# A change to a kernel

A Trainium2 kernel in raw Bass. Each change is traced through the code before it is run; then its result is given, and at the end why.

## The inputs

From the reference program:

~~~python
kernel_name = 'mk_adj_ffn_d1_adj_r2_368e29'
~~~

The reference program's inputs, by name, type and shape:

~~~text
x: float32 [2048, 256]
adj: int32 [2048, 2048]
L0_gnn_W_self: float32 [256, 256]
L0_gnn_b_self: float32 [256]
L0_gnn_W_nb: float32 [256, 256]
L0_gnn_b_nb: float32 [256]
L0_gnn_W_comb: float32 [512, 256]
L0_gnn_b_comb: float32 [256]
L0_ffn_gate_w: float32 [256, 8]
L0_ffn_gate_b: float32 [8]
L0_ffn_w1: float32 [8, 256, 1024]
L0_ffn_b1: float32 [8, 1024]
L0_ffn_w2: float32 [8, 1024, 256]
L0_ffn_b2: float32 [8, 256]
~~~

## The kernel

This version passes the check below. Parts that the changes do not touch are left out, as marked.

~~~python
from contextlib import ExitStack
import concourse.bass as bass
from concourse import mybir
F32 = mybir.dt.float32
F16 = mybir.dt.float16
BF16 = mybir.dt.bfloat16
I32 = mybir.dt.int32
U32 = mybir.dt.uint32
ALU = mybir.AluOpType
ACT = mybir.ActivationFunctionType
AX = mybir.AxisListType.X
RADD = bass.bass_isa.ReduceOp.add
AT = bass.IndirectOffsetOnAxis
P = 128
EPS = 1e-5
TOP_EXP = 15
def wait(eng, sem, value):
    if isinstance(value, int) and value <= 0:
        return
    eng.wait_ge(sem, value)
def gnn_moe_kernel(nc, x, adj, w_self, b_self, w_nb, b_nb, w_comb, b_comb,
                   gate_w, gate_b, w1, b1, w2, b2, out):
    N, D = x.shape
    E, _, I = w1.shape
    KD = D // P
    KI = I // P
    NT = N // P
    HJ = NT // 2
    SLOT_TILES = (2 * N + E * (P - 1)) // P
    BLOCKS = N // P
    ROW = D + 2
    assert NT == 2 * E and BLOCKS * E == P and KD == 2
    hrows = nc.dram_tensor("hrows", [N, ROW], F32, kind="Internal").ap()
    idtab = nc.dram_tensor("idtab", [P, P], I32, kind="Internal").ap()
    idtab_flat = idtab.rearrange("b (s a) -> (b s) a", a=1)
    with ExitStack() as ctx:
        def sb(name, shape, dt):
            return ctx.enter_context(nc.sbuf_tensor(name, shape, dt))
        def psum(name, shape, dt):
            return ctx.enter_context(nc.psum_tensor(name, shape, dt))
        def sem(name):
            return ctx.enter_context(nc.semaphore(name))
# ... lines 43 to 45 left out
        XH = sb("XH", [P, NT, D + 2], F16)
        XL = sb("XL", [P, NT, D], F16)
        adj_rows = sb("adj_rows", [P, 2, N], BF16)
        w_stage = sb("w_stage", [P, 2, KD * I], F32)
        maskT = sb("maskT", [P, 2, NT, P], F16)
        scr1 = W1L[:, E // 2:E].rearrange("p e k i -> p (e k i)").bitcast(F32)
        scr2 = W2S[:, 3 * E // 4:E].rearrange("p e k i -> p (e k i)").bitcast(F32)
# ... lines 53 to 59 left out
        NB = E * KI + 2 * KD
# ... lines 61 to 63 left out
        wn_prod = sb("wn_prod", [P, KD, D], F32)
        bias = sb("bias", [P, D], F32)
        gw = sb("gw", [P, KD, E], F32)
        gb = sb("gb", [P, E], F32)
# ... lines 68 to 72 left out
        before = sb("before", [P, P], BF16)
# ... lines 74 to 166 left out
        XL_flat = XL[:].rearrange("p t d -> p (t d)")
        mt_flat = maskT[:].rearrange("p u j s -> p (u j s)")
        xg = mt_flat[:, 0:4 * ROW].bitcast(F32).rearrange("p (b d) -> p b d", b=2)
        xgT = mt_flat[:, 2080:3104].rearrange("p (b j s) -> p b j s", b=2, j=4)
# ... lines 171 to 174 left out
        bank = [psum(f"bank{i}", [P, 512], F32) for i in range(8)]
        mask_ps = [bank[i][:].bitcast(BF16).rearrange("p (j s) -> p j s", s=P) for i in range(2)]
        agg_ps = [bank[2], bank[3]]
        deg_ps = bank[4][:, 0:1]
# ... lines 179 to 197 left out
        s_setTc = sem("s_setTc")
        s_setP = sem("s_setP")
        s_setPc = sem("s_setPc")
        s_bcols = sem("s_bcols")
        s_bias = sem("s_bias")
        s_b1T = sem("s_b1T")
        s_b1s = sem("s_b1s")
# ... lines 205 to 213 left out
        s_idst = [sem(f"s_idst{u}") for u in range(2)]
        s_tr = [sem("s_trA"), sem("s_trB")]
        s_mask = [sem("s_maskA"), sem("s_maskB")]
        s_agg = sem("s_agg")
        s_deg = sem("s_deg")
        s_rdeg = sem("s_rdeg")
# ... lines 220 to 285 left out
        def stage_w(u):
            return w_stage[:, u].rearrange("p (k i) -> p k i", k=KD if u == 0 else KI)
        def wsplit(u, e):
            if u == 0:
                hi, lo = W1H[:, e], W1L[:, e]
            else:
                hi, lo = W2S[:, e, :, 0:D], W2S[:, e, :, D:2 * D]
            return hi.rearrange("p a k i -> p (a k) i"), lo.rearrange("p a k i -> p (a k) i")
        ROUTE_LAST = NT + 1
        SLOT_LAST = NT + 2
        LAST = NT + 3
        def graph_steps(eng, step):
            for s in range(6):
                step(s, s % 2, s // 2)
            with eng.Fori(0, NT // 2 - 5) as q:
                for u in range(2):
                    step(q * 2 + (6 + u), u, q + 3)
            for s in range(NT - 4, LAST + 1):
                step(s, s % 2, s // 2)
        def is_step(s, lo, hi):
            return not isinstance(s, int) or lo <= s <= hi
        def slot_steps(eng, step, new_round=None, rounds=(SLOT_TILES - 3) // 4, end=SLOT_TILES):
            step(0, 0, 0)
            step(1, 1, 0)
            with eng.Fori(0, rounds) as q:
                if new_round:
                    new_round()
                for j in range(4):
                    step(q * 4 + (2 + j), j % 2, q * 2 + (1 + j // 2), j == 3)
            if new_round:
                new_round()
            for t in range(2 + 4 * rounds, end):
                step(t, t % 2, t // 2)
# ... lines 319 to 321 left out
        def _(sp):
# ... lines 323 to 328 left out
            sp.dma_start(b_rows[E * KI + KD:NB, :], b_nb.rearrange("(k p) -> k p", p=P)).then_inc(s_small, 16)
            sp.dma_start(bias[:], b_comb.partition_broadcast(P)).then_inc(s_small, 16)
            sp.dma_start(gw[:], gate_w.rearrange("(k p) e -> p k e", p=P)).then_inc(s_small, 16)
            sp.dma_start(gb[:], gate_b.partition_broadcast(P)).then_inc(s_small, 16)
            sp.dma_start(b_rows[0:E * KI, :], b1.rearrange("e (c p) -> (e c) p", p=P)).then_inc(s_small, 16)
            def load_w(i, u, k):
                src = w1_t if u == 0 else w2_t
                e = k
                sp.dma_start(stage_w(u), src[bass.ds(e, 1)].rearrange("a p k i -> p (a k) i")).then_inc(s_w[u], 16)
            load_w(0, 0, 0)
            load_w(1, 1, 0)
            def step(s, u, k):
                if isinstance(s, int) and s == NT - 1:
                    sp.wait_ge(s_tr[1], NT)
                    sp.dma_start(b2_all, b2.rearrange("e d -> (e d)").partition_broadcast(P).rearrange("p (e d) -> p e d", e=E)).then_inc(s_b2, 16)
                if is_step(s, 0, NT - 1):
                    wait(sp, s_h, s - 1)
                    wait(sp, s_x1st[u], 16 * k)
                    sp.dma_start(x1[:, u], x_t[bass.ds(s, 1)].rearrange("t p d -> p (t d)")).then_inc(s_x[u], 16)
                if is_step(s, 1, NT - 2):
                    wait(sp, s_wlo, s)
                    load_w(s + 1, 1 - u, k + u)
                if is_step(s, 1, NT):
                    wait(sp, s_x1, s)
                    sp.dma_start(out_t[bass.ds(s - 1, 1)].rearrange("t p d -> p (t d)"), x1[:, 1 - u]).then_inc(s_x1st[1 - u], 16)
                if is_step(s, 2, ROUTE_LAST):
                    wait(sp, s_hlo, s - 1)
                    wait(sp, s_meta, s - 1)
                    sp.dma_start(hrows_t[bass.ds(s - 2, 1)].rearrange("t p d -> p (t d)"), hrow[:, u]).then_inc(s_hst[u], 16)
            graph_steps(sp, step)
            sp.wait_ge(s_whi, NT)
            sp.wait_ge(s_agg, NT)
            sp.wait_ge(s_table, 2)
            def step(t, u, k, last_of_round=False):
                e = sp.value_load(tile_expert[0:1, bass.ds(t, 1)], min_val=0, max_val=E - 1)
                wait(sp, s_mm1[1], t - 1)
                sp.dma_start(w1h_now[:, u], W1H[:, bass.ds(e, 1)].rearrange("p a k i -> p (a k) i")).then_inc(s_wnow[u], 16)
            slot_steps(sp, step)
        @block.gpsimd
        def _(pool):
# ... lines 369 to 374 left out
            def load_adj(s, u):
                pool.dma_start(adj_rows[:, u], adj_t[bass.ds(s, 1)].rearrange("t p j -> p (t j)")).then_inc(s_adj[u], 16)
            load_adj(0, 0)
            load_adj(1, 1)
            for t in (ident_f, ident_b, ident_h):
                pool.affine_select(out=t[:], in_=t[:], compare_op=ALU.not_equal, fill=1.0, base=0,
                                   pattern=[[-1, P]], channel_multiplier=1).then_inc(s_const, 1)
            pool.affine_select(out=before[:], in_=before[:], compare_op=ALU.is_gt, fill=0.0, base=0,
                               pattern=[[1, P]], channel_multiplier=-1).then_inc(s_const, 1)
            pool.memset(ones_b[:], 1.0).then_inc(s_const, 1)
# ... lines 385 to 398 left out
            pool.wait_ge(s_idz, 16)
            pool.wait_ge(s_tr[1], 1)
            load_adj(2, 0)
            pool.wait_ge(s_b1q, 2)
            pool.partition_all_reduce(b1fro[:], b1q[:], P, RADD).then_inc(s_b1f, 1)
            def step(s, u, k):
                if is_step(s, 4, LAST):
                    wait(pool, s_dest, s - 3)
                    pool.nop(nofuse=True)
                    pool.tensor_copy(ids_now[:, u], slot_ids[:, bass.ds((s - 4) * 2, 2)]).then_inc(s_idn, 1)
                    wait(pool, s_idn, s - 3)
                    pool.nop(nofuse=True)
                    for c in range(2):
                        pool.indirect_dma_start(out=idtab_flat, out_offset=AT(ap=dest_i[:, u, c:c + 1], axis=0),
                                                in_=ids_now[:, u, c:c + 1], in_offset=None).then_inc(s_idst[u], 16)
                if is_step(s, 2, ROUTE_LAST):
                    wait(pool, s_hst[u], 16 * (k - 1))
                    pool.nop(nofuse=True)
                    wait(pool, s_h, s - 1)
                    pool.nop(nofuse=True)
                    halves = hrow[:, u, 0:D].bitcast(F16)
                    pool.tensor_copy(halves[:, 0:D], h32[:]).then_inc(s_hhi, 1)
                    wait(pool, s_hhi, s - 1)
                    pool.nop(nofuse=True)
                    pool.tensor_tensor(halves[:, D:2 * D], h32[:], halves[:, 0:D], ALU.subtract).then_inc(s_hlo, 1)
                if is_step(s, 0, NT - 4):
                    wait(pool, s_tr[1], s + 2)
                    pool.nop(nofuse=True)
                    load_adj(s + 3, 1 - u)
                if is_step(s, 1, NT):
                    wait(pool, s_ve, s)
                    pool.nop(nofuse=True)
                    pool.tensor_tensor(rs2[:, 1 - u:2 - u], ve2[:, 1 - u:2 - u], minus_half[:, 0:1], ALU.pow).then_inc(s_pow, 1)
                    wait(pool, s_pow, s)
                    pool.nop(nofuse=True)
                    pool.tensor_scalar(nmr2[:, 1 - u:2 - u], rs2[:, 1 - u:2 - u], mv2[:, 1 - u, 0:1], -1.0, ALU.mult, ALU.mult).then_inc(s_rs, 1)
                if is_step(s, 0, NT - 1):
                    wait(pool, s_sq, s + 1)
                    pool.nop(nofuse=True)
                    pool.partition_all_reduce(fro_now[:, u:u + 1], ssq[:, u:u + 1], P, RADD).then_inc(s_fro, 1)
            graph_steps(pool, step)
            for u in range(2):
                pool.wait_ge(s_idst[u], 32 * (NT // 2))
            pool.wait_ge(s_blk, 1)
            pool.indirect_dma_start(out=ids[0:SLOT_TILES, :], out_offset=None, in_=idtab,
                                    in_offset=AT(ap=blk_i[0:SLOT_TILES, 0:1], axis=0)).then_inc(s_ids, 16)
            for u in range(2):
                pool.wait_ge(s_hst[u], 16 * (NT // 2))
                pool.wait_ge(s_x1st[u], 16 * (NT // 2))
            pool.wait_ge(s_table, 1)
            def gather(t, u):
                pool.tensor_copy(src_now[:, u:u + 1], tile_src[:, bass.ds(t, 1)]).then_inc(s_src, 1)
                wait(pool, s_src, t + 1)
                pool.nop(nofuse=True)
                pool.indirect_dma_start(out=xg[:, u], out_offset=None, in_=hrows,
                                        in_offset=AT(ap=src_now[:, u:u + 1], axis=0)).then_inc(s_xg[u], 16)
            def gather_next(t, u):
                wait(pool, s_wsel, t - 1)
                pool.nop(nofuse=True)
                wait(pool, s_xgT, t - 1)
                pool.nop(nofuse=True)
                gather(t, u)
            gather(0, 0)
            gather(1, 1)
            pool.wait_ge(s_table, 4)
            gather_next(2, 0)
            def scatter(t, u):
                pool.tensor_copy(dst_now[:, u:u + 1], tile_dst[:, bass.ds(t, 1)]).then_inc(s_dst, 1)
                wait(pool, s_dst, t + 1)
                pool.nop(nofuse=True)
                wait(pool, s_yg, t + 1)
                pool.nop(nofuse=True)
                wait(pool, s_add, 16 * t)
                pool.nop(nofuse=True)
                pool.indirect_dma_start(out=out, out_offset=AT(ap=dst_now[:, u:u + 1], axis=0),
                                        in_=yg[:, u], in_offset=None, bounds_check=N - 1, oob_is_err=False,
                                        compute_op=ALU.add).then_inc(s_add, 16)
            def step(t, u, k, last_of_round=False):
                if is_step(t, 0, SLOT_TILES - 4):
                    gather_next(t + 3, 1 - u)
                if is_step(t, 1, SLOT_TILES):
                    scatter(t - 1, 1 - u)
            slot_steps(pool, step, rounds=(SLOT_TILES - 7) // 4, end=SLOT_TILES + 1)
            pool.wait_ge(s_add, 16 * SLOT_TILES)
        @block.scalar
        def _(act):
            def high(g):
                act.wait_ge(s_xn, g + 1)
                act.activation(XH[:, 4 * g:4 * g + 4, 0:D], x0[:, 4 * g:4 * g + 4], ACT.Copy).then_inc(s_xh, 1)
            high(0)
            for i, (src, dst) in enumerate(((bank[2], selfT), (bank[3], nbT))):
                act.wait_ge(s_setT, i + 1)
                act.activation(dst, src[:].rearrange("p (k d) -> p k d", k=KD), ACT.Copy).then_inc(s_setTc, 1)
            for g in range(1, 4):
                high(g)
            for i, (src, dst) in enumerate(((bank[4], ws_prod), (bank[5], wn_prod))):
                act.wait_ge(s_setP, i + 1)
                act.activation(dst[:], src[:].rearrange("p (k d) -> p k d", k=KD), ACT.Copy).then_inc(s_setPc, 1)
            def step(s, u, k):
                if is_step(s, 1, NT):
                    wait(act, s_pre, s)
                    wait(act, s_rdeg, s)
                    wait(act, s_prec, s - 1)
                    act.activation(mean_nb[:], pre_ps[:, 0:D], ACT.Copy, scale=rdeg[:, 1 - u:2 - u]).then_inc(s_nb, 1)
                if is_step(s, 2, ROUTE_LAST):
                    wait(act, s_ht, s - 1)
                    wait(act, s_lg, s - 2)
                    act.activation(hT[:], hT_ps, ACT.Copy).then_inc(s_htc, 1)
                if is_step(s, 0, NT - 1):
                    wait(act, s_agg, s + 1)
                    wait(act, s_pre, s)
                    act.activation(cT[:], agg_ps[u][:].rearrange("p (k s) -> p k s", s=P), ACT.Copy).then_inc(s_ctc, 1)
                if is_step(s, 1, NT):
                    hi, _ = wsplit(1 - u, bass.ds(k if u else k - 1, 1))
                    wait(act, s_scale, s)
                    act.activation(hi, stage_w(1 - u), ACT.Copy,
                                   scale=w_scale[:, bass.ds(s - 1, 1)].bitcast(F32)).then_inc(s_whi, 1)
                if is_step(s, 2, ROUTE_LAST):
                    wait(act, s_shift, s - 1)
                    act.activation(pexp[:], lshift[:], ACT.Exp, accum_out=psum_e[:]).then_inc(s_pexp, 1)
                if is_step(s, 0, NT - 1):
                    junk, _ = wsplit(u, bass.ds(k, 1))
                    wait(act, s_w[u], 16 * (k + 1))
                    wait(act, s_frc, s - 1)
                    act.activation(junk, stage_w(u), ACT.Square, accum_out=ssq[:, u:u + 1]).then_inc(s_sq, 1)
                if is_step(s, 1, NT):
                    wait(act, s_rs, s)
                    wait(act, s_ht, s - 1)
                    wait(act, s_hlo, s - 1)
                    act.activation(h32[:], x1[:, 1 - u], ACT.Identity, bias=nmr2[:, 1 - u:2 - u], scale=rs2[:, 1 - u:2 - u]).then_inc(s_h, 1)
                if is_step(s, 2, ROUTE_LAST):
                    wait(act, s_vdiff, s - 1)
                    act.activation(ediff[:], vdiff[:], ACT.Exp).then_inc(s_ediff, 1)
            graph_steps(act, step)
            act.wait_ge(s_param, 1)
            act.wait_ge(s_wlo, NT)
            act.wait_ge(s_table, 2)
            def step(t, u, k, last_of_round=False):
                e = act.value_load(tile_expert[0:1, bass.ds(t, 1)], min_val=0, max_val=E - 1)
                for half in range(2):
                    wait(act, s_mm1[half], t + 1)
                    wait(act, s_hidl[half], t)
                    for c in range(4 * half, 4 * half + 4):
                        src = bank[1 + 2 * u + half][:, (c % 4) * P:(c % 4 + 1) * P]
                        ins = act.activation(act32[:, c], src, ACT.Relu, scale=scaleA[:, bass.ds(e, 1)],
                                             bias=biasA[:, bass.ds(e, 1), c:c + 1].rearrange("p a c -> p (a c)"))
                    ins.then_inc(s_act[half], 1)
            slot_steps(act, step)
        @block.vector
        def _(dve):
            for g in range(7):
                if g < 4:
                    dve.wait_ge(s_xin[g], 16)
                    for t in range(4 * g, 4 * g + 4):
                        dve.bn_stats(ln_stat[:, t], x0[:, t]).then_inc(s_stat, 1)
                if 1 <= g < 5:
                    part = slice(4 * g - 4, 4 * g)
                    dve.wait_ge(s_stat, 4 * g)
                    for t in range(4 * g - 4, 4 * g):
                        dve.bn_aggr(ln_mv[:, t], ln_stat[:, t]).then_inc(s_aggr, 1)
                    dve.wait_ge(s_aggr, 4 * g)
                    dve.tensor_scalar(ln_ve[:, part], ln_mv[:, part, 1], EPS, None, ALU.add).then_inc(s_lnv, 1)
                if 2 <= g < 6:
                    dve.wait_ge(s_rstd, g - 1)
                    for t in range(4 * g - 8, 4 * g - 4):
                        ins = dve.tensor_scalar(x0[:, t], x0[:, t], ln_mv[:, t, 0:1], ln_rs[:, t:t + 1], ALU.subtract, ALU.mult)
                        if t % 4 < 3:
                            ins.then_inc(s_set, 1)
                    ins.then_inc(s_xn, 1)
                if g >= 3:
                    part = slice(4 * g - 12, 4 * g - 8)
                    dve.wait_ge(s_set, 3 * (g - 2))
                    dve.wait_ge(s_xn, g - 2)
                    dve.wait_ge(s_xh, g - 2)
                    dve.tensor_tensor(XL[:, part], x0[:, part], XH[:, part, 0:D], ALU.subtract).then_inc(s_xl, 1)
            GATE = 11
            SLOT = 3
            LN = 2
            PIECES = 4
            PIECE = KD * I // PIECES
            def mask(s, u):
                for half in range(2):
                    wait(dve, s_tr[half], s + 1)
                    wait(dve, s_agg, s - 1)
                    dve.tensor_scalar(maskT[:, u, HJ * half:HJ * (half + 1)], mask_ps[half], 0.0, None,
                                      ALU.is_gt).then_inc(s_mask[half], 1)
            mask(0, 0)
            dve.wait_ge(s_b1T, 1)
            dve.tensor_copy(bT[:], bank[7][:, 0:NB]).then_inc(s_b1q, 1)
            dve.wait_ge(s_b1q, 1)
            for i in range(2 * KD):
                dve.tensor_scalar(bias_cols[:, i], ones_b[:], bT[:, E * KI + i:E * KI + i + 1], None, ALU.mult).then_inc(s_bcols, 1)
            dve.tensor_tensor(b1sq, bT[:, 0:E * KI], bT[:, 0:E * KI], ALU.mult).then_inc(s_b1s, 1)
            dve.wait_ge(s_b1s, 1)
            dve.tensor_reduce(b1q[:], b1sq.rearrange("p (e c) -> p e c", e=E), AX, ALU.add).then_inc(s_b1q, 1)
            def step(s, u, k):
                o = 1 - u
                if isinstance(s, int) and s == 1:
                    dve.wait_ge(s_setP, 3)
                    dve.tensor_tensor(bias[:], bank[6][:, 0:D], bias[:], ALU.add).then_inc(s_bias, 1)
                if is_step(s, 1, NT):
                    col = bass.ds(s - 1, 1)
                    wait(dve, s_fro, s)
                    dve.tensor_scalar(half_exp[:, col], fro_now[:, o:o + 1].bitcast(I32), 24, None, ALU.logical_shift_right).then_inc(s_scl, 1)
                    dve.tensor_copy(fro[:, col], fro_now[:, o:o + 1]).then_inc(s_frc, 1)
                    wait(dve, s_scl, s)
                    dve.tensor_scalar(w_scale[:, col], half_exp[:, col], -float(2 ** 23), float((189 + TOP_EXP) * 2 ** 23),
                                      ALU.mult, ALU.add).then_inc(s_scale, 1)
                if is_step(s, 0, NT - 2):
                    mask(s + 1, o)
                pieces = 0
                def low_pieces(n):
                    nonlocal pieces
                    if not is_step(s, 1, NT) or (isinstance(s, int) and s == NT and n < PIECES):
                        return
                    hi, lo = wsplit(o, bass.ds(k if u else k - 1, 1))
                    if pieces == 0:
                        wait(dve, s_whi, s)
                    for i in range(pieces, min(pieces + n, PIECES)):
                        width = I if o == 0 else D
                        blk, at = divmod(i * PIECE, width)
                        blk = slice(blk, blk + max(1, PIECE // width))
                        at = slice(at, at + min(PIECE, width))
                        ins = dve.scalar_tensor_tensor(out=lo[:, blk, at], in0=stage_w(o)[:, blk, at],
                                                       scalar=w_scale[:, bass.ds(s - 1, 1)].bitcast(F32),
                                                       in1=hi[:, blk, at], op0=ALU.mult, op1=ALU.subtract)
                        pieces = i + 1
                        if pieces == PIECES:
                            ins.then_inc(s_wlo, 1)
                finishes, counts = is_step(s, 1, NT), is_step(s, 0, NT - 1)
                routes, slots = is_step(s, 2, ROUTE_LAST), is_step(s, 3, SLOT_LAST)
                c, f = s - 1, (s - 1) * LN
                r, g = s - 2, (s - 2) * GATE
                if finishes:
                    wait(dve, s_nb, c + 1)
                    dve.tensor_tensor(pre[:], mean_nb[:], pre_ps[:, D:2 * D], ALU.add).then_inc(s_prec, 1)
                if finishes:
                    wait(dve, s_prec, c + 1)
                    wait(dve, s_x[o], 16 * (k + u))
                    dve.scalar_tensor_tensor(out=x1[:, o], in0=pre[:], scalar=0.0, in1=x1[:, o],
                                             op0=ALU.max, op1=ALU.add).then_inc(s_x1, 1)
                if finishes:
                    wait(dve, s_x1, c + 1)
                    dve.bn_stats(st2[:], x1[:, o]).then_inc(s_ln, 1)
                    low_pieces(1)
                    wait(dve, s_ln, f + 1)
                    dve.nop(nofuse=True)
                    dve.bn_aggr(mv2[:, o], st2[:]).then_inc(s_ln, 1)
                if routes:
                    wait(dve, s_lg, r + 1)
                if slots:
                    wait(dve, s_rank, s - 2)
                    dve.tensor_tensor(place[:], rank_ps, expert_base[:], ALU.add).then_inc(s_slot, 1)
                if routes:
                    dve.tensor_tensor(lg[:], lg_ps, gb[:], ALU.add).then_inc(s_lgc, 1)
                if finishes:
                    wait(dve, s_ln, f + 2)
                    dve.tensor_scalar(ve2[:, o:o + 1], mv2[:, o, 1:2], EPS, None, ALU.add).then_inc(s_ve, 1)
                if counts:
                    wait(dve, s_agg, s + 1)
                    wait(dve, s_nb, s - 1)
                    dve.tensor_scalar(deg[:, u:u + 1], deg_ps, 1.0, None, ALU.max).then_inc(s_deg, 1)
                if routes:
                    wait(dve, s_lgc, r + 1)
                    dve.tensor_reduce(lmax[:], lg[:], AX, ALU.max).then_inc(s_gate, 1)
                if counts:
                    wait(dve, s_deg, s + 1)
                    dve.reciprocal(rdeg[:, u:u + 1], deg[:, u:u + 1]).then_inc(s_rdeg, 1)
                if slots:
                    dve.tensor_tensor(chosen_sum[:], chosen_sum[:], chosen[:, o], ALU.add).then_inc(s_slot, 1)
                    wait(dve, s_slot, (s - 3) * SLOT + 2)
                    for c in range(2):
                        ins = dve.tensor_tensor_reduce(pjunk[:, c], place[:], pick[:, o, c], 1.0, 0.0, ALU.mult, ALU.add, dest[:, c:c + 1])
                    ins.then_inc(s_slot, 1)
                if routes:
                    wait(dve, s_gate, g + 1)
                    dve.tensor_scalar(lshift[:], lg[:], lmax[:], None, ALU.subtract).then_inc(s_shift, 1)
                if slots:
                    wait(dve, s_slot, (s - 3) * SLOT + 3)
                    wait(dve, s_idst[o], 32 * (k - 2 + u))
                    dve.tensor_copy(dest_i[:, o], dest[:]).then_inc(s_dest, 1)
                low_pieces(1)
                if routes:
                    wait(dve, s_pexp, r + 1)
                    dve.reciprocal(prec[:], psum_e[:]).then_inc(s_gate, 1)
                    wait(dve, s_gate, g + 2)
                    dve.tensor_scalar(prob[:], pexp[:], prec[:], None, ALU.mult).then_inc(s_gate, 1)
                    low_pieces(1)
                    wait(dve, s_gate, g + 3)
                    dve.nop(nofuse=True)
                    dve.max(top[:], prob[:]).then_inc(s_gate, 1)
                    low_pieces(1)
                    wait(dve, s_gate, g + 4)
                    dve.tensor_tensor(vdiff[:], top[:, 1:2], top[:, 0:1], ALU.subtract).then_inc(s_vdiff, 1)
                    dve.max_index(top_i[:], top[:], prob[:]).then_inc(s_gate, 1)
                    wait(dve, s_gate, g + 5)
                    dve.tensor_copy(top_f[:], top_i[:, 0:2]).then_inc(s_gate, 1)
                    wait(dve, s_ediff, r + 1)
                    dve.tensor_scalar(eplus[:], ediff[:], 1.0, None, ALU.add).then_inc(s_gate, 1)
                    wait(dve, s_gate, g + 6)
                    for c in range(2):
                        dve.tensor_scalar(pick[:, u, c], iota_e[:], top_f[:, c:c + 1], None, ALU.is_equal).then_inc(s_gate, 1)
                    wait(dve, s_gate, g + 7)
                    dve.reciprocal(gate0[:], eplus[:]).then_inc(s_gate, 1)
                    wait(dve, s_gate, g + 9)
                    wait(dve, s_rank, r - 1)
                    dve.tensor_tensor(chosen[:, u], pick[:, u, 0], pick[:, u, 1], ALU.add).then_inc(s_chosen, 1)
                    wait(dve, s_gate, g + 10)
                    wait(dve, s_hst[u], 16 * (k - 1))
                    meta = hrow[:, u, D:ROW]
                    dve.tensor_copy(meta[:, 0:1], gate0[:]).then_inc(s_gate, 1)
                    dve.scalar_tensor_tensor(out=meta[:, 1:2], in0=ediff[:], scalar=-1.0, in1=gate0[:],
                                             op0=ALU.add, op1=ALU.mult).then_inc(s_meta, 1)
                low_pieces(PIECES)
            graph_steps(dve, step)
            dve.wait_ge(s_cnt, 1)
            n = 0
            def link(*group):
                nonlocal n
                for ins in group:
                    ins.then_inc(s_tab, 1)
                    n += 1
                dve.wait_ge(s_tab, n)
            link(dve.tensor_copy(cnt[:], cnt_ps))
            link(dve.tensor_scalar(cnt_i[:], cnt[:], float(P - 1), None, ALU.add))
            link(dve.tensor_scalar(tiles_i[:], cnt_i[:], 7, None, ALU.logical_shift_right))
            link(dve.tensor_copy(ntile[:], tiles_i[:]))
            src = ntile[:]
            for i, d in enumerate((1, 2, 4)):
                link(dve.tensor_copy(pfx[:, i, 0:d], src[:, 0:d]),
                     dve.tensor_tensor(pfx[:, i, d:E], src[:, d:E], src[:, 0:E - d], ALU.add))
                src = pfx[:, i]
            link(dve.tensor_tensor(start_t[:], src, ntile[:], ALU.subtract),
                 dve.tensor_scalar(past[:], src, iota_p[:], None, ALU.is_le))
            link(dve.scalar_tensor_tensor(out=owns[:], in0=start_t[:], scalar=iota_p[:], in1=past[:], op0=ALU.is_le, op1=ALU.subtract),
                 dve.tensor_scalar(local[:], start_t[:], iota_p[:], -1.0, ALU.subtract, ALU.mult))
            link(dve.tensor_tensor(blk[:], local[:], expert_blk[:], ALU.add),
                 dve.scalar_tensor_tensor(out=left[:], in0=local[:], scalar=-float(P), in1=cnt[:], op0=ALU.mult, op1=ALU.add))
            link(*[dve.tensor_tensor_reduce(tjunk[:, i], t[:], owns[:], 1.0, 0.0, ALU.mult, ALU.add, tcol[:, i:i + 1])
                   for i, t in enumerate((blk, left, iota_e))])
            dve.tensor_copy(blk_i[:], tcol[:, 0:1]).then_inc(s_blk, 1)
            dve.wait_ge(s_b1f, 1)
            m = 0
            def plink(ins):
                nonlocal m
                ins.then_inc(s_prm, 1)
                m += 1
                dve.wait_ge(s_prm, m)
            step_bits = float(2 ** 23)
            by_tensor = "p (e u) -> p e u"
            plink(dve.tensor_scalar(w_inv[:], half_exp[:], step_bits, float((65 - TOP_EXP) * 2 ** 23), ALU.mult, ALU.add))
            plink(dve.tensor_scalar(hq[:], b1fro[:], 2.0, None, ALU.mult))
            plink(dve.scalar_tensor_tensor(out=hq[:], in0=fro[:].rearrange(by_tensor, u=2)[:, :, 0], scalar=2.0 * D, in1=hq[:],
                                           op0=ALU.mult, op1=ALU.add))
            plink(dve.tensor_scalar(h_half[:], hq[:].bitcast(I32), 24, None, ALU.logical_shift_right))
            plink(dve.tensor_scalar(h_scale[:], h_half[:], -step_bits, float((189 + TOP_EXP) * 2 ** 23), ALU.mult, ALU.add))
            plink(dve.tensor_scalar(h_inv[:], h_half[:], step_bits, float((65 - TOP_EXP) * 2 ** 23), ALU.mult, ALU.add))
            inv = w_inv[:].bitcast(F32).rearrange(by_tensor, u=2)
            plink(dve.tensor_tensor(scaleA[:], h_scale[:].bitcast(F32), inv[:, :, 0], ALU.mult))
            plink(dve.tensor_tensor(scaleY[:], h_inv[:].bitcast(F32), inv[:, :, 1], ALU.mult))
            hs = h_scale[:].bitcast(F32)
            dve.tensor_tensor(biasA[:], b1T, hs.unsqueeze(2).to_broadcast([P, E, KI]), ALU.mult).then_inc(s_param, 1)
            R = SLOT_TILES
            link(dve.tensor_scalar(beyond[0:R, :], iota_f[0:R, :], tcol[0:R, 1:2], 2.0 * N, ALU.is_ge, ALU.mult))
            dve.wait_ge(s_ids, 16)
            link(dve.tensor_scalar(tok_i[0:R, 0], ids[0:R, :], 1, None, ALU.logical_shift_right),
                 dve.tensor_scalar(tok_i[0:R, 1], ids[0:R, :], 1, None, ALU.bitwise_and))
            link(dve.tensor_copy(tok_f[0:R, 0], tok_i[0:R, 0]),
                 dve.tensor_copy(tok_f[0:R, 2], tok_i[0:R, 1]))
            dve.tensor_tensor(tok_f[0:R, 1], tok_f[0:R, 0], beyond[0:R, :], ALU.add).then_inc(s_tokf, 1)
            dve.wait_ge(s_tabT, 1)
            dve.tensor_copy(tile_src[:], bank[4][:, 0:R]).then_inc(s_table, 1)
            dve.tensor_copy(tile_expert[:], bank[4][0:1, 192:192 + R]).then_inc(s_table, 1)
            dve.tensor_copy(tile_dst[:], bank[4][:, 64:64 + R]).then_inc(s_table, 1)
            dve.tensor_copy(tile_choice[:], bank[4][:, 128:128 + R]).then_inc(s_table, 1)
            dve.wait_ge(s_table, 4)
            dve.wait_ge(s_b2, 16)
            def rows_turned(t, u):
                wait(dve, s_xgT, t + 1)
                wait(dve, s_mm1[1], t - 1)
                dve.tensor_copy(xgT[:, u], bank[0][:, 0:2 * P].bitcast(F16).rearrange("p (j s) -> p j s", s=P)).then_inc(s_xgc, 1)
                meta = xg[:, u, D:ROW]
                dve.scalar_tensor_tensor(out=gate[:, bass.ds(t, 1)], in0=meta[:, 1:2], scalar=tile_choice[:, bass.ds(t, 1)],
                                         in1=meta[:, 0:1], op0=ALU.mult, op1=ALU.add).then_inc(s_wsel, 1)
            def rows_out(t, u):
                e = dve.value_load(tile_expert[0:1, bass.ds(t, 1)], min_val=0, max_val=E - 1)
                wait(dve, s_mm2, t + 1)
                wait(dve, s_yg, t)
                dve.scalar_tensor_tensor(out=y32, in0=bank[5 + u][:, D:2 * D], scalar=scaleY[:, bass.ds(e, 1)],
                                         in1=b2_all[:, bass.ds(e, 1)].rearrange("p a d -> p (a d)"),
                                         op0=ALU.mult, op1=ALU.add).then_inc(s_ylo, 1)
                wait(dve, s_ylo, t + 1)
                dve.scalar_tensor_tensor(out=y32, in0=bank[5 + u][:, 0:D], scalar=scaleY[:, bass.ds(e, 1)],
                                         in1=y32, op0=ALU.mult, op1=ALU.add).then_inc(s_y32, 1)
                wait(dve, s_y32, t + 1)
                wait(dve, s_wsel, t + 1)
                if not isinstance(t, int) or t >= 2:
                    wait(dve, s_add, (t - 1) * 16)
                dve.tensor_scalar(yg[:, u], y32, gate[:, bass.ds(t, 1)], None, ALU.mult).then_inc(s_yg, 1)
            rows_turned(0, 0)
            def step(t, u, k, last_of_round=False):
                for half in range(2):
                    part = slice(4 * half, 4 * half + 4)
                    wait(dve, s_act[half], t + 1)
                    wait(dve, s_mm2, t - 1)
                    dve.tensor_copy(hid_h[:, u, part], act32[:, part]).then_inc(s_hidh[half], 1)
                    wait(dve, s_hidh[half], t + 1)
                    dve.tensor_tensor(hid_l[:, u, part], act32[:, part], hid_h[:, u, part], ALU.subtract).then_inc(s_hidl[half], 1)
                    if half == 0 and is_step(t, 0, SLOT_TILES - 2):
                        rows_turned(t + 1, 1 - u)
                if not isinstance(t, int) or t >= 1:
                    rows_out(t - 1, 1 - u)
            slot_steps(dve, step)
            rows_out(SLOT_TILES - 1, 0)
        @block.tensor
        def _(pe):
            def transpose_rows(s, u, k):
                wait(pe, s_adj[u], 16 * (k + 1))
                for half in range(2):
                    wait(pe, s_mask[half], s)
                    for j in range(HJ):
                        at = (half * HJ + j) * P
                        ins = pe.transpose(mask_ps[half][:, j], adj_rows[:, u, at:at + P], ident_b[:])
                    ins.then_inc(s_tr[half], 1)
            def aggregate(s, u, half):
                for j in range(HJ * half, HJ * (half + 1)):
                    if isinstance(s, int) and s == 0 and j % 4 == 0:
                        pe.wait_ge(s_xl, j // 4 + 1)
                    for kd in range(KD):
                        cols = slice(kd * P, (kd + 1) * P)
                        pe.matmul(agg_ps[u][:, cols], XH[:, j, cols], maskT[:, u, j], start=(j == 0 and kd == 0), stop=False)
                        pe.matmul(agg_ps[u][:, cols], XL[:, j, cols], maskT[:, u, j], start=False, stop=(j == NT - 1 and kd == KD - 1))
            pe.wait_ge(s_const, 14)
            pe.wait_ge(s_wself, 32)
            for src, dst in ((raw_self, bank[2]), (raw_nb, bank[3])):
                for kb in range(KD):
                    for ka in range(KD):
                        at = kb * D + ka * P
                        ins = pe.transpose(dst[:, at:at + P], src[:, ka, kb * P:(kb + 1) * P], ident_f[:])
                ins.then_inc(s_setT, 1)
            transpose_rows(0, 0, 0)
            pe.wait_ge(s_wcomb, 16)
            for i, (src, dst) in enumerate(((selfT, bank[4]), (nbT, bank[5]))):
                pe.wait_ge(s_setTc, i + 1)
                for ka in range(KD):
                    for kb in range(KD):
                        ins = pe.matmul(dst[:, ka * D:(ka + 1) * D], src[:, kb, ka * P:(ka + 1) * P], raw_comb[:, i * KD + kb],
                                        start=(kb == 0), stop=(kb == KD - 1))
                ins.then_inc(s_setP, 1)
                if i == 0:
                    pe.wait_ge(s_small, 96)
                    pe.transpose(bank[7][:, 0:NB], b_rows, ident_f[0:NB, 0:NB]).then_inc(s_b1T, 1)
            def bias_product():
                pe.wait_ge(s_bcols, 2 * KD)
                for i in range(2 * KD):
                    ins = pe.matmul(bank[6][:, 0:D], bias_cols[:, i], raw_comb[:, i], start=(i == 0), stop=(i == 2 * KD - 1))
                ins.then_inc(s_setP, 1)
                pe.wait_ge(s_setPc, 2)
                pe.wait_ge(s_bias, 1)
                pe.wait_ge(s_b1q, 1)
            def step(s, u, k):
                if is_step(s, 0, NT - 1):
                    wait(pe, s_mask[0], s + 1)
                    wait(pe, s_ctc, s - 1)
                    aggregate(s, u, 0)
                if is_step(s, 0, NT - 2):
                    transpose_rows(s + 1, 1 - u, k + u)
                if is_step(s, 0, NT - 1):
                    wait(pe, s_mask[1], s + 1)
                    aggregate(s, u, 1)
                if is_step(s, 1, NT):
                    wait(pe, s_ctc, s)
                    wait(pe, s_prec, s - 1)
                    for kd in range(KD):
                        pe.matmul(pre_ps[:, 0:D], cT[:, kd], wn_prod[:, kd], start=(kd == 0), stop=(kd == KD - 1))
                    for kd in range(KD):
                        pe.matmul(pre_ps[:, D:2 * D], cT[:, KD + kd], ws_prod[:, kd], start=(kd == 0), stop=False)
                    pe.matmul(pre_ps[:, D:2 * D], ident_f[:], bias[:], start=False, stop=True).then_inc(s_pre, 1)
                if is_step(s, 2, ROUTE_LAST):
                    wait(pe, s_h, s - 1)
                    wait(pe, s_htc, s - 2)
                    for kd in range(KD):
                        ins = pe.transpose(hT_ps[:, kd], h32[:, kd * P:(kd + 1) * P], ident_f[:])
                    ins.then_inc(s_ht, 1)
                if is_step(s, 0, NT - 1):
                    for kd in range(KD):
                        cols = slice(kd * P, (kd + 1) * P)
                        dst = agg_ps[u][:, D + kd * P:D + (kd + 1) * P]
                        pe.matmul(dst, XH[:, bass.ds(s, 1), cols].rearrange("p a d -> p (a d)"), ident_h[:], start=True, stop=False)
                        ins = pe.matmul(dst, XL[:, bass.ds(s, 1), cols].rearrange("p a d -> p (a d)"), ident_h[:], start=False, stop=True)
                    if isinstance(s, int) and s == 0:
                        pe.wait_ge(s_setPc, 1)
                    wait(pe, s_rdeg, s)
                    for j in range(NT):
                        ins = pe.matmul(deg_ps, maskT[:, u, j], XH[:, j, D:D + 1], start=(j == 0), stop=(j == NT - 1))
                    ins.then_inc(s_agg, 1)
                if isinstance(s, int) and s == 0:
                    bias_product()
                if is_step(s, 3, SLOT_LAST):
                    wait(pe, s_chosen, s - 2)
                    wait(pe, s_dest, s - 3)
                    wait(pe, s_lgc, s - 2)
                    pe.matmul(rank_ps, before[:], chosen[:, 1 - u], start=True, stop=False)
                    pe.matmul(rank_ps, ones_b[:], chosen_sum[:], start=False, stop=True).then_inc(s_rank, 1)
                if is_step(s, 2, ROUTE_LAST):
                    wait(pe, s_htc, s - 1)
                    wait(pe, s_lgc, s - 2)
                    for kd in range(KD):
                        ins = pe.matmul(lg_ps, hT[:, kd], gw[:, kd], start=(kd == 0), stop=(kd == KD - 1))
                    ins.then_inc(s_lg, 1)
# ... lines 909 to 912 left out
            R = SLOT_TILES
# ... lines 914 to 916 left out
            def turn_rows(t, u, k):
                wait(pe, s_xg[u], 16 * (k + 1))
                for j in range(4):
                    ins = pe.transpose(bank[0][:, 64 * j:64 * (j + 1)].bitcast(F16), xg[:, u, j * 64:(j + 1) * 64].bitcast(F16), ident_h[:])
                ins.then_inc(s_xgT, 1)
            def expert_of(t):
                return pe.value_load(tile_expert[0:1, bass.ds(t, 1)], min_val=0, max_val=E - 1)
# ... lines 924 to 936 left out
            def down(e, t, u, c):
                if c % 4 == 0:
                    wait(pe, s_hidl[c // 4], t + 1)
                both = W2S[:, bass.ds(e, 1), c].rearrange("p a d -> p (a d)")
                hi = W2S[:, bass.ds(e, 1), c, 0:D].rearrange("p a d -> p (a d)")
                pe.matmul(bank[5 + u][:], hid_h[:, u, c], both, start=(c == 0), stop=False)
                ins = pe.matmul(bank[5 + u][:, 0:D], hid_l[:, u, c], hi, start=False, stop=(c == KI - 1))
                if c == KI - 1:
                    ins.then_inc(s_mm2, 1)
# ... lines 946 to 948 left out
            pe.wait_ge(s_wnow[0], 16)
            e_last = e_next = None
            def new_round():
                nonlocal e_last, e_next
                e_last = e_next = None
            def step(t, u, k, last_of_round=False):
                nonlocal e_last, e_next
                e_now = expert_of(t) if e_next is None else e_next
                if e_last is None and is_step(t, 1, SLOT_TILES):
                    e_last = expert_of(t - 1)
                for c in range(KI):
                    if c == KI - 1 and is_step(t, 0, SLOT_TILES - 2):
                        wait(pe, s_wnow[1 - u], 16 * (k + u + 1))
                    up(e_now, t, u, c)
                    if is_step(t, 1, SLOT_TILES):
                        down(e_last, t - 1, 1 - u, c)
                    if c == 3 and is_step(t, 0, SLOT_TILES - 2):
                        turn_rows(t + 1, 1 - u, k + u)
                    if c == 5:
                        e_next = expert_of(t + 1) if is_step(t, 0, SLOT_TILES - 2) and not last_of_round else None
                e_last = e_now
            slot_steps(pe, step, new_round)
            for c in range(KI):
                down(e_last, SLOT_TILES - 1, 0, c)
_INS = ['x', 'adj', 'L0_gnn_W_self', 'L0_gnn_b_self', 'L0_gnn_W_nb', 'L0_gnn_b_nb', 'L0_gnn_W_comb', 'L0_gnn_b_comb',
        'L0_ffn_gate_w', 'L0_ffn_gate_b', 'L0_ffn_w1', 'L0_ffn_b1', 'L0_ffn_w2', 'L0_ffn_b2']
_OUTS = [((2048, 256), 'float32')]
def kernel(**inputs):
# ... lines 977 to 982 left out
    for name in _INS:
        a = _np.ascontiguousarray(inputs[name])
        arrays[f"in_{name}_dram"] = a
        args.append(nc.dram_tensor(f"in_{name}_dram", a.shape, _mybir.dt.from_np(a.dtype), kind="ExternalInput").ap())
    for i, (shape, dtype) in enumerate(_OUTS):
        dt = _mybir.dt.from_np(_np.dtype(dtype))
        args.append(nc.dram_tensor(f"out_{i}_dram", shape, dt, kind="ExternalOutput").ap())
# ... lines 990 to 994 left out
~~~

## The check

Each version is built for the chip and then run in the instruction-level simulator with its race detector on. The run must end, and the outputs must be finite and agree with the reference within bounds. A version can fail by a data race, a semaphore race, a deadlock, NaN or inf, wrong values, a read of memory that it has not written, or a refusal by the build. The simulator fills memory that was never written with NaN and refuses most reads of bytes that still belong to an earlier tile. The race detector takes semaphore waits and drains, with what follows from them, as order. Queue order serves between TensorE's matmuls and transposes, except in the row-tile case below; on another engine it does not order a compute instruction's write after an earlier compute instruction's read, whatever the distance. It also counts as data races, when nothing orders them, two engines on one PSUM bank and 32-partition quadrant, reads included; two matmuls from different row tiles of one tiling mode into one bank and quadrant; and two Pool instructions in which different Q7 cores both read or both write the same 16 partitions, the cores being counted from each operand's start partition. A wait on an engine's compute instruction covers its earlier compute instructions. Most reads of SBUF or PSUM bytes last written under another tensor's name are refused, padding included.

## Change 1, to the kernel above

~~~diff
--- before.py
+++ after.py
@@ -576,13 +576,13 @@
             LN = 2
             PIECES = 4
             PIECE = KD * I // PIECES
-            def mask(s, u):
-                for half in range(2):
-                    wait(dve, s_tr[half], s + 1)
-                    wait(dve, s_agg, s - 1)
-                    dve.tensor_scalar(maskT[:, u, HJ * half:HJ * (half + 1)], mask_ps[half], 0.0, None,
-                                      ALU.is_gt).then_inc(s_mask[half], 1)
-            mask(0, 0)
+            def mask(s, u, half):
+                wait(dve, s_tr[half], s + 1)
+                wait(dve, s_agg, s - 1)
+                dve.tensor_scalar(maskT[:, u, HJ * half:HJ * (half + 1)], mask_ps[half], 0.0, None,
+                                  ALU.is_gt).then_inc(s_mask[half], 1)
+            mask(0, 0, 0)
+            mask(0, 0, 1)
             dve.wait_ge(s_b1T, 1)
             dve.tensor_copy(bT[:], bank[7][:, 0:NB]).then_inc(s_b1q, 1)
             dve.wait_ge(s_b1q, 1)
@@ -593,9 +593,6 @@
             dve.tensor_reduce(b1q[:], b1sq.rearrange("p (e c) -> p e c", e=E), AX, ALU.add).then_inc(s_b1q, 1)
             def step(s, u, k):
                 o = 1 - u
-                if isinstance(s, int) and s == 1:
-                    dve.wait_ge(s_setP, 3)
-                    dve.tensor_tensor(bias[:], bank[6][:, 0:D], bias[:], ALU.add).then_inc(s_bias, 1)
                 if is_step(s, 1, NT):
                     col = bass.ds(s - 1, 1)
                     wait(dve, s_fro, s)
@@ -604,8 +601,11 @@
                     wait(dve, s_scl, s)
                     dve.tensor_scalar(w_scale[:, col], half_exp[:, col], -float(2 ** 23), float((189 + TOP_EXP) * 2 ** 23),
                                       ALU.mult, ALU.add).then_inc(s_scale, 1)
-                if is_step(s, 0, NT - 2):
-                    mask(s + 1, o)
+                if isinstance(s, int) and s == 0:
+                    mask(1, 1, 0)
+                    mask(1, 1, 1)
+                    dve.wait_ge(s_setP, 3)
+                    dve.tensor_tensor(bias[:], bank[6][:, 0:D], bias[:], ALU.add).then_inc(s_bias, 1)
                 pieces = 0
                 def low_pieces(n):
                     nonlocal pieces
@@ -691,10 +691,16 @@
                     wait(dve, s_gate, g + 4)
                     dve.tensor_tensor(vdiff[:], top[:, 1:2], top[:, 0:1], ALU.subtract).then_inc(s_vdiff, 1)
                     dve.max_index(top_i[:], top[:], prob[:]).then_inc(s_gate, 1)
+                if is_step(s, 0, NT - 3):
+                    mask(s + 2, u, 0)
+                if routes:
                     wait(dve, s_gate, g + 5)
                     dve.tensor_copy(top_f[:], top_i[:, 0:2]).then_inc(s_gate, 1)
                     wait(dve, s_ediff, r + 1)
                     dve.tensor_scalar(eplus[:], ediff[:], 1.0, None, ALU.add).then_inc(s_gate, 1)
+                if is_step(s, 0, NT - 3):
+                    mask(s + 2, u, 1)
+                if routes:
                     wait(dve, s_gate, g + 6)
                     for c in range(2):
                         dve.tensor_scalar(pick[:, u, c], iota_e[:], top_f[:, c:c + 1], None, ALU.is_equal).then_inc(s_gate, 1)
~~~

### Trace

1. Hunks in order.
   - `mask(s, u)` becomes `mask(s, u, half)`. It touches maskT[:, u], mask_ps (banks 0 and 1), s_tr, s_agg and s_mask.
   - `mask(0, 0)` becomes two calls, halves 0 and 1.
   - The s == 1 block (s_setP 3, bank[6], bias, s_bias) leaves the top of the step.
   - At s == 0, `mask(1, 1, 0)`, `mask(1, 1, 1)` and the bias block are placed after the scale code. The per-step `mask(s + 1, o)` goes.
   - In steps 0..NT-3, `mask(s + 2, u, 0)` follows max_index and `mask(s + 2, u, 1)` follows eplus. The `routes` block is split in three.

2. Coverage and parity. With D = 256 and N = 2048, NT is 16. graph_steps gives s = 0..5, then three rounds for 6..11, then 12..19. Masks: 0 before the loop, 1 and 2 in step 0, 3 in step 1, 8 in step 6, 15 in step 13 (NT-3). Each tile gets one mask per half, in order. Tile s+2 has the parity of s, so slot `u` is right. Inside the Fori `is_step` is always true, and s = 6..11 all need a mask. s_mask[half] ends at 16, as PE expects.

3. Does the early mask overwrite maskT[:, u] while tile s is still being aggregated? `mask(s + 2, ...)` waits s_agg >= (s+2)-1 = s+1. PE attaches that increment to the last degree matmul of tile s, and matmuls complete in program order on TensorE (the Trainium skill, "TensorE: Matmul & The Clock Gate"). Both aggregate halves precede it, so the slot is free.

4. Banks 0 and 1. mask_ps[half] holds 8×128 bf16, which is 2 KiB, a whole bank. PE's transpose_rows(t) waits s_mask[half] >= t, so mask(t-1) has read the bank; mask(t) waits s_tr[half] >= t+1, set by the last transpose. Moving the DVE side earlier leaves this handshake intact. No PE write meets a DVE read there.

5. Deadlock question: mask(s+2) in DVE step s needs s_tr = s+3, which PE makes in its step s+1. Does PE need anything from DVE later than that mask?
   - PE step s waits s_mask s+1 on both halves (DVE step s-1), s_prec s-1, s_rdeg s, s_chosen s-2, s_dest s-3 and s_lgc s-2. All come from DVE step s-1 or earlier.
   - PE step s also waits s_htc s-1. ACT's step s makes it, after s_pre s, s_prec s-1 and s_lg s-2.
   - PE step s+1 before the transposes waits s_mask[0] s+2 (DVE step s-1) and s_ctc s (ACT step s-1). Inside transpose_rows(s+2) it waits s_mask[0] and s_mask[1] at s+2, again from DVE step s-1.

   Nothing here comes from after the mask in DVE step s.

6. The same question through Pool. Tile s+2 of adj is loaded in Pool step s-1, after s_tr[1] >= s+1, which PE step s-1 gives. Before it Pool waits s_dest s-4, s_hst for the hrow used two tiles earlier, and s_h s-2. That store is SP step s-3, which needs s_meta s-4 from DVE step s-3. All of these lie in the past of DVE step s.

7. First trips by hand. Step 0: mask(1) needs s_tr = 2, from PE step 0 after aggregate(0, 0, 0), and s_agg 0. Then DVE waits s_setP 3. PE reaches bias_product after the tile 0 degree matmuls; these need s_setPc 1 and s_rdeg 0, and bias_product needs s_bcols 4, issued before DVE's loop. DVE adds bias, then waits s_agg 1, already given, and writes rdeg. mask(2) needs s_tr = 3 from PE step 1, and PE leaves bias_product on s_bias 1, already raised. In PE step 1, s_adj[0] = 32 comes from `load_adj(2, 0)` ahead of Pool's loop.

8. Step 1 has no `routes`, so only two low pieces run before mask(3); s_wlo 1 rises after it. SP's `load_w(2)` waits on that. Does PE step 2 need it before transpose_rows(3)? Tile 2's weights feed ACT's Square of step 2, whereas PE's aggregate(2, ..., 0) needs s_ctc 1 from ACT step 0 and s_mask[0] 3 from DVE step 0. PE step 1 needs s_ctc 1, s_prec 0 and s_rdeg 1. load_adj(3) is in Pool step 0. No cycle. From step 2 on, four pieces are done before the mask, up to the one after `dve.max`.

9. s_ediff is awaited between the two halves. ACT's ediff follows vdiff (s_vdiff s-1, ahead of both masks) and h32, which needs s_rs s and s_hlo s-1 from Pool step s. Pool gets there after s_tr[1] s+2, from PE step s. No part waits on mask(s+2).

10. Middle and end. Step 8: mask(10) waits s_tr 11 and s_agg 9, from PE step 9's transposes and PE step 8. Step 13: mask(15) waits s_tr 16, and PE step 14 does transpose_rows(15), its last. Later DVE steps issue none.

11. The bias move: who orders its operands? s_setP 3 is the last bias matmul in bank 6, and PE passed `s_small, 96` earlier, so the DMA into bias has landed. PE then stops on s_bias before reusing bank 6 or reading bias. Both producers are ordered.

12. Lost order: s_mask s+1 formerly implied DVE's scale code of step s-1 and the pick, chosen and meta of step s-2. Their users have their own waits. PE uses s_chosen; ACT's rewrite of ediff waits s_vdiff; pexp waits s_shift; ACT's hi waits s_scale. Pool's rewrite of fro_now waits s_sq, behind ACT's s_frc s-1. SP's store waits s_meta. chosen_sum is covered by s_dest s-3. On the DVE side, every removed s_tr/s_agg wait now occurs no later in the queue, so later DVE instructions inherit no less.

13. Other PSUM banks. The lines assigning lg_ps, rank_ps, hT_ps, pre_ps and cnt_ps are left out. The DVE reads of deg, rank and lg still precede mask(s+2) in step s, and PE step s+2 waits for that mask; formerly it waited for a mask at the top of DVE step s+1, so those reads stay covered. Explicit s_lgc, s_rdeg and s_prec waits remain too.

14. DVE self-hazards: top_f still waits s_gate g+5, eplus s_ediff, pick g+6. The inserted masks touch only maskT and PSUM banks 0 and 1. tensor_scalar from PSUM to SBUF is the same operand form.

15. No fault is found. The riskiest access is the write of maskT[:, u] for tile s+2 during step s, closed by `wait(dve, s_agg, s - 1)` with s replaced by s+2; the riskiest wait is s_tr s+3, which PE step s+1 satisfies from masks of DVE step s-1. The forecast is a pass; the residue is the left-out PSUM layout.

Verdict before the run: it passes the check (chance of passing: 88 in 100).

### Result

The version passed the check.

## Why change 1 passed

A near version deadlocked:

~~~text
DeadlockException: Deadlock detected!
simulate(): machine quiescent with 5 timeline(s) still parked — deadlock:
  Core 0: DVE waits for PE, PE waits for DVE.
  The program has branches, so an instruction said to be still to come may never run.
  Core 0: DVE is stuck at I-2131 (EventSemaphore, just before kernel.py:582): s_trA (Sem140) is 2 and must be >= 3. PE I-3825 (Matmult, kernel.py:828) would add 1, but comes 41 instructions after I-3783, where PE is stuck; 9 more instructions would add to it.
[cut]
~~~

From that version to this one:

~~~diff
--- before.py
+++ after.py
@@ -594,7 +594,4 @@
             def step(s, u, k):
                 o = 1 - u
-                if isinstance(s, int) and s == 1:
-                    dve.wait_ge(s_setP, 3)
-                    dve.tensor_tensor(bias[:], bank[6][:, 0:D], bias[:], ALU.add).then_inc(s_bias, 1)
                 if is_step(s, 1, NT):
                     col = bass.ds(s - 1, 1)
@@ -608,4 +605,6 @@
                     mask(1, 1, 0)
                     mask(1, 1, 1)
+                    dve.wait_ge(s_setP, 3)
+                    dve.tensor_tensor(bias[:], bank[6][:, 0:D], bias[:], ALU.add).then_inc(s_bias, 1)
                 pieces = 0
                 def low_pieces(n):
~~~

The risky place is DVE step 0. After the shift ahead, `mask(s + 2, u, 0)` runs there for tile 2 and waits for s_tr 3. PE makes that only in `transpose_rows(2)` of its step 1, behind `bias_product()`, whose closing waits include `pe.wait_ge(s_bias, 1)`. The sum that raises s_bias must therefore precede the tile 2 mask in DVE's queue. The new block at `s == 0`, after `mask(1, 1, 1)`, keeps it so. PE reaches its third s_setP increment without that mask: tile 1's masks need only its step 0 transposes.

The near version left the sum under `s == 1`. DVE then parks in step 0 with s_trA "2 and must be >= 3", while the increment comes 41 instructions after PE's stuck I-3783. Likely that is the s_bias wait: 32 aggregate matmuls and eight transposes follow it, the last of them I-3825. Moving the sum is the only difference. In the kernel before the change, step 0 masked only tile 1, so `s == 1` was early enough.

The rule comes from the code: DVE may not wait for PE work queued behind a PE wait that only a later DVE instruction satisfies. Later trips keep a step of slack: mask(s+2) needs PE step s+1, whose mask waits come from DVE step s-1. The chip is not run.

The trace in hindsight. Step 7 decided it: it runs DVE step 0 against `bias_product()` and finds s_bias already raised. One false item, in step 5: "waits s_mask s+1 on both halves (DVE step s-1)". For s of 2 or more, s_mask s+1 comes from mask(s), issued in DVE step s-2; s_mask s+2 comes from step s-1. The conclusion "step s-1 or earlier" still holds. Step 11 takes 96 on s_small to include the bias load; five of the loads are printed and the rest stand in left-out lines. Step 13 rests on the left-out PSUM assignments. The pass settles both doubts for the simulator.

To carry over. When one engine's wait is moved a trip earlier, run the first trips against the other engine's one-off waits: whatever that engine awaits from the first one, directly or through another engine, before the needed increment must be issued ahead of the moved wait.
